# Pre-layernorm residual graph aggregation with weights halving per neighbour rank

A Trainium2 kernel in Tile, and a series of changes to it. Each change is traced through the code, then its result is given.

SP loads `adj` as 64 tiles of [128, 2048] into eight `a_sb` slots; `convert` turns them into bytes, PE transposes them, and `totals`, `suffix` and `clamp` count the neighbours that follow each sub-block. `place` builds a halving exponent v in five PSUM banks; `weigh` makes an F32R `wk` tile from it by `Exp`, and `aggregate` multiplies `wk` with the normalised, projected features `hr` into the "acc" bank. For two (u, k) pairs of the last unit, listed in `QUICK`, VectorE builds the weights instead: `encode` and `cut` form float bit patterns, paired with the scaled copy `low`. After each row group `drain`, `turn_back` and `finish` add the sum to `xr`, which `store` and the last `finish` write out. A Python list scheduler gives every task a time `at` that follows its `needs` and its slot accounting in `places`; the code is emitted in `at` order, no-sync edges keep that order on each compute engine, and Tile supplies semaphores and slots.

## The reference

~~~python
import numpy as np
import jax
import jax.numpy as jnp
def _softmax(x, axis=-1):
    return jax.nn.softmax(x, axis=axis)
def _gelu(x):
    return jax.nn.gelu(x, approximate=True)
def _silu(x):
    return jax.nn.silu(x)
def _sigmoid(x):
    return jax.nn.sigmoid(x)
def _layernorm(x, axis=-1, eps=1e-5):
    m = jnp.mean(x, axis=axis, keepdims=True)
    v = jnp.var(x, axis=axis, keepdims=True)
    return (x - m) / jnp.sqrt(v + eps)
def _scatter_add(tgt, idx, src, axis=0):
    return tgt.at[idx].add(src)
def _segment_sum(src, seg, n):
    return jax.ops.segment_sum(src, seg, n)
kernel_name = 'mk_adj_preln_d1_adj_64_b566e2'
def setup_inputs(seed: int = 0):
    np.random.seed(seed)
    _w = jnp.asarray
    def _rec_inputs():
        import jax
        import jax.numpy as jnp
        _gk = jax.random.key(seed)
        x = -9.806e-05 + 1 * jax.random.normal(jax.random.fold_in(_gk, 1), (4096, 64), jnp.float32)
        _w = (1.0 + jnp.arange(4096, dtype=jnp.float32)) ** -0.5
        _w = _w / _w.mean()
        _pij = jnp.clip(0.00390625 * _w[:, None] * _w[None, :], 0.0, 1.0)
        _a = jax.random.uniform(jax.random.fold_in(_gk, 2), (4096, 4096)) < _pij
        _af = _a.astype(jnp.float32)
        adj = _af
        return x, adj
    x, adj = _rec_inputs()
    def _L0_gnn_setup():
        import jax, jax.numpy as jnp
        import numpy as np
        N, D_IN, D_OUT = (8192, 64, 64)
        MAX_NEIGH = 100
        DECAY = 0.5
        key = jax.random.key(seed)
        k1, k2, k3, k4 = jax.random.split(key, 4)
        stdv = 1.0 / np.sqrt(D_OUT)
        inputs = {'input': jax.random.normal(k1, (N, D_IN), dtype=jnp.float32), 'adj': jax.random.randint(k2, (N, N), 0, 2).astype(jnp.float32), 'weight': jax.random.uniform(k3, (D_IN, D_OUT), minval=-stdv, maxval=stdv, dtype=jnp.float32), 'bias': jax.random.uniform(k4, (D_OUT,), minval=-stdv, maxval=stdv, dtype=jnp.float32)}
        return inputs
    _L0_gnn_all = _L0_gnn_setup()
    _L0_gnn_in = {k: v for k, v in _L0_gnn_all.items() if k in ('weight', 'bias', )}
    del _L0_gnn_all
    return {
        "x": x,
        "adj": adj,
        "L0_gnn_weight": _L0_gnn_in["weight"],
        "L0_gnn_bias": _L0_gnn_in["bias"],
    }
def reference(x, adj, L0_gnn_weight, L0_gnn_bias):
    import jax
    import jax.numpy as jnp
    def _L0_gnn_ref(input, adj, weight, bias):
        import jax, jax.numpy as jnp
        import numpy as np
        N, D_IN, D_OUT = (8192, 64, 64)
        MAX_NEIGH = 100
        DECAY = 0.5
        support = input @ weight
        mask = (adj != 0).astype(support.dtype)
        rank = jnp.cumsum(mask, axis=1)
        deg = rank[:, -1:]
        k = jnp.minimum(deg, float(MAX_NEIGH))
        pos = rank - (deg - k)
        w = mask * jnp.where(pos > 0, DECAY ** (k - pos), 0.0)
        out = w @ support + bias
        return out
    h = jnp.maximum(_layernorm(x, axis=-1), 0.0)
    x = x + _L0_gnn_ref(h, adj, L0_gnn_weight, L0_gnn_bias)
    return x
~~~

## The kernel

This version passes the check below.

~~~python
from contextlib import ExitStack
import concourse.bass as bass
import concourse.tile as tile
from concourse import mybir
from concourse.masks import make_identity
from concourse._compat import with_exitstack
F32 = mybir.dt.float32
F32R = mybir.dt.float32r
BF16 = mybir.dt.bfloat16
F16 = mybir.dt.float16
I8 = mybir.dt.int8
I32 = mybir.dt.int32
U32 = mybir.dt.uint32
U8 = mybir.dt.uint8
AF = mybir.ActivationFunctionType
ALU = mybir.AluOpType
AX = mybir.AxisListType
PE_E, DVE_E, ACT_E, POOL_E = (nc_engine for nc_engine in (
    mybir.EngineType.PE, mybir.EngineType.DVE, mybir.EngineType.Activation, mybir.EngineType.Pool))
MAX_NEIGH = 100
EPS = 1e-5
OFF = 104
SUB = 32
UNIT = 2.0 ** -9
LN2 = 0.6931471805599453
@with_exitstack
def kernel_body(
    ctx: ExitStack,
    tc: tile.TileContext,
    x: bass.AP,
    adj: bass.AP,
    weight: bass.AP,
    bias: bass.AP,
    out: bass.AP,
):
    nc = tc.nc
    P = 128
    N, D = x.shape
    B = N // P
    E = 4
    H = 2
    HB = B // H
    CB = HB // E
    RT = N // P
    HT = RT // H
    TG = 4
    W = TG * P
    G = RT // TG
    UNITS = [(g, c * P * E, n) for g in range(G) for c, n in ((4, 4), (0, 4))]
    U = len(UNITS)
    UT = [(u, tt) for u in range(U) for tt in range(TG)]
    NT = len(UT)
    POS = [sum(UNITS[v][2] for v, _ in UT[:n]) // 2 for n in range(NT + 1)]
    NP = 2 * CB
    QUICK = (U - 1, 0), (U - 1, 4)
    NA = 8
    NV = 5
    NB = 2
    const = ctx.enter_context(tc.tile_pool(name="const", bufs=1))
    setup = ctx.enter_context(tc.tile_pool(name="setup", bufs=1))
    apool = ctx.enter_context(tc.tile_pool(name="apool", bufs=NA))
    bpool = ctx.enter_context(tc.tile_pool(name="bpool", bufs=6))
    mpool = ctx.enter_context(tc.tile_pool(name="mpool", bufs=3))
    wpool = ctx.enter_context(tc.tile_pool(name="wpool", bufs=NP + 4))
    dpool = ctx.enter_context(tc.tile_pool(name="dpool", bufs=2))
    bhpool = ctx.enter_context(tc.tile_pool(name="bhpool", bufs=3))
    opool = ctx.enter_context(tc.tile_pool(name="opool", bufs=1))
    ps_t = ctx.enter_context(tc.tile_pool(name="ps_t", bufs=NB, space=bass.MemoryType.PSUM))
    ps_v = ctx.enter_context(tc.tile_pool(name="ps_v", bufs=NV, space=bass.MemoryType.PSUM))
    ps_a = ctx.enter_context(tc.tile_pool(name="ps_a", bufs=1, space=bass.MemoryType.PSUM))
    adj_v = adj.rearrange("(r p t) n -> p r t n", r=H, t=HT)
    out_v = out.rearrange("(r p t) d -> p r t d", r=H, t=HT)
    tiles = {}
    xt = mpool.tile([P, CB, W, 2], F16, name="mt").rearrange("p c i e -> p (c i e)").bitcast(F32)
    xr = const.tile([P, H, HT, D], F32, name="xr")
    xr_v = x.rearrange("(r p t) d -> p r t d", r=H, t=HT)
    def load(n):
        u, tt = UT[n]
        g, c0, cb = UNITS[u]
        t = g * TG + tt
        tiles[n] = apool.tile([P, N // H], F32, tag="a_sb", name="a_sb")
        nc.sync.dma_start(tiles[n][:, :cb * E * P], adj_v[:, t // HT, t % HT, c0:c0 + cb * E * P])
    def fetch(r):
        nc.sync.dma_start(xr[:, r, :, :], xr_v[:, r, :, :])
    w2 = setup.tile([P, H, D], F32, name="w2")
    bias_sb = const.tile([P, 1], F32, name="bias_sb")
    def load_rest():
        nc.sync.dma_start(bias_sb[:D], bias.rearrange("(d o) -> d o", o=1))
    junk = setup.tile([P, 2 * P], BF16, name="junk")
    nc.vector.memset(junk, 0.0)
    nc.vector.memset(w2, 0.0)
    nc.vector.memset(bias_sb, 0.0)
    for h in range(H):
        nc.scalar.dma_start(w2[h * D:(h + 1) * D, h, :], weight)
    pi = setup.tile([P, 6], I32, name="pi")
    nc.gpsimd.iota(pi[:, 0:1], pattern=[[0, 1]], base=0, channel_multiplier=1)
    bits = setup.tile([P, 5], I32, name="bits")
    for i, b in enumerate((4, 96, 3, 31, 24)):
        nc.gpsimd.memset(bits[:, i:i + 1], b)
    thr, later, excess = {}, {}, {}
    for cb in sorted({cb for g, c0, cb in UNITS}):
        thr[cb] = setup.tile([P, 4, SUB], F32, name=f"thr{cb}")
        later[cb] = const.tile([P, 2, P], F16, name=f"later{cb}")
        excess[cb] = const.tile([P, 1], F32, name=f"excess{cb}")
        nc.gpsimd.memset(thr[cb], 4096.0)
        nc.gpsimd.iota(thr[cb][:, :, 4:4 + 4 * cb].rearrange("p j (a f c) -> p j a f c", f=2, c=4),
                       pattern=[[1, 4]] + [[32, 2]] * (cb == CB) + [[16, 2], [4, 4]], base=0, channel_multiplier=0,
                       allow_small_or_imprecise_dtypes=True)
        nc.gpsimd.memset(thr[cb][:, :, 0:1], -1.0)
    idx = setup.tile([P, 2, 4, SUB], F32, name="idx")
    nc.gpsimd.iota(idx, pattern=[[8, 2], [1, 4], [0, SUB]], base=4, channel_multiplier=0, allow_small_or_imprecise_dtypes=True)
    base = 257 * OFF + 1088 * (OFF - SUB + 1)
    fours = setup.tile([P, 2, 4], F32, name="fours")
    nc.gpsimd.iota(fours[:, 0, :], pattern=[[1, 4]], base=20, channel_multiplier=0, allow_small_or_imprecise_dtypes=True)
    for i, c in enumerate((1088 * UNIT, 2.0 ** 23 * UNIT, base * UNIT // 1, base * UNIT % 1)):
        nc.gpsimd.memset(fours[:, 1, i:i + 1], c)
    lane = setup.tile([P, 4, SUB], F32, name="lane")
    nc.gpsimd.iota(lane, pattern=[[0, 4], [1, SUB]], base=0, channel_multiplier=0, allow_small_or_imprecise_dtypes=True)
    ident = const.tile([P, P], F32, name="ident")
    make_identity(nc, ident)
    less = setup.tile([P, H, D], F32, name="less")
    nc.vector.memset(less, 0.0)
    ones = setup.tile([P, H], F32, name="ones")
    nc.vector.memset(ones, 0.0)
    for h in range(H):
        nc.vector.memset(ones[h * D:(h + 1) * D, h:h + 1], 1.0)
    for h in range(H):
        q = slice(h * D, (h + 1) * D)
        nc.vector.tensor_scalar(less[q, h, :], ident[q, q], -1.0 / D, None, op0=ALU.add)
    tri = const.tile([P, P], F16, name="tri")
    nc.gpsimd.memset(tri, 1.0)
    nc.gpsimd.affine_select(out=tri, in_=tri, compare_op=ALU.is_gt, fill=0.0, base=0,
                            pattern=[[-1, P]], channel_multiplier=1)
    nc.gpsimd.affine_select(out=tri.rearrange("p (b l) -> p b l", l=SUB), in_=tri.rearrange("p (b l) -> p b l", l=SUB),
                            compare_op=ALU.is_ge, fill=0.0, base=SUB - 1, pattern=[[SUB, 4], [0, SUB]], channel_multiplier=-1)
    nc.gpsimd.affine_select(out=tri, in_=tri, compare_op=ALU.not_equal, fill=-float(OFF), base=0,
                            pattern=[[-1, P]], channel_multiplier=1)
    band = const.tile([P, 2 * SUB - 4], F16, name="band")
    nc.gpsimd.memset(band, 0.0)
    for q in range(4):
        nc.gpsimd.memset(band[q * SUB:(q + 1) * SUB, SUB - 4 + q:SUB - 3 + q], 1.0)
    over = setup.tile([P, 1], F16, name="over")
    nc.gpsimd.memset(over, 136.0)
    floor = const.tile([P, 1], F32, name="floor")
    nc.gpsimd.memset(floor, -38.0 * LN2)
    pf = setup.tile([P, 6], F32, name="pf")
    row = pf[:, 4:5]
    where = const.tile([P, 2, P], F16, name="where")
    one = setup.tile([P, 1], F32, name="one")
    used = setup.tile([P, 2], F32, name="used")
    def order_of(cb):
        sub = setup.tile([P, 2], F32, name=f"sub{cb}")
        nc.vector.scalar_tensor_tensor(sub[:, 0:1], pf[:, 1:2], 8.0 if cb == CB else 2.0, pf[:, 3:4], op0=ALU.mult, op1=ALU.add)
        nc.vector.scalar_tensor_tensor(sub[:, 0:1], pf[:, 2:3], 0.125, sub[:, 0:1], op0=ALU.mult, op1=ALU.add)
        nc.vector.tensor_scalar(sub[:, 1:2], sub[:, 0:1], 16.0, None, op0=ALU.add)
        nc.vector.memset(sub[:1, 0:1], 4000.0)
        for f in range(2):
            nc.vector.tensor_scalar(later[cb][:, f, :], thr[cb].rearrange("p j r -> p (j r)"), sub[:, f:f + 1], used[:, f:f + 1],
                                    op0=ALU.is_lt, op1=ALU.mult)
    def constants(n):
        if n == 0:
            nc.vector.tensor_tensor(pi[:, 1:], pi[:, 0:1].to_broadcast([P, 5]), bits, op=ALU.bitwise_and)
            nc.vector.tensor_copy(pf, pi)
            nc.vector.tensor_scalar(used, pf[:, 5:6].to_broadcast([P, 2]), 8.0, None, op0=ALU.is_equal)
            nc.vector.memset(used[:1, 0:1], 1.0)
            nc.vector.tensor_scalar(one, row, 20.0, -1.0, op0=ALU.is_ge, op1=ALU.mult)
        elif n == 1:
            col = setup.tile([P, 5], F32, name="col")
            nc.vector.scalar_tensor_tensor(col[:, :4], fours[:, 0, :], row, fours[:, 1, :], op0=ALU.is_equal, op1=ALU.mult)
            nc.vector.reduce_sum(col[:, 4:5], col[:, 1:4], axis=AX.X)
            fixed = setup.tile([P, 4, SUB], F32, name="fixed")
            nc.vector.tensor_scalar(fixed, lane, col[:, 0:1], col[:, 4:5], op0=ALU.mult, op1=ALU.add)
            row4 = setup.tile([P, 1], F32, name="row4")
            nc.vector.tensor_scalar(row4, row, -4.0, None, op0=ALU.add)
            pick = setup.tile([P, 2, P], F32, name="pick")
            idx_v = idx.rearrange("p a j l -> p a (j l)")
            nc.vector.tensor_scalar(pick, idx_v, row, 2.0 ** -8, op0=ALU.is_equal, op1=ALU.mult)
            nc.vector.scalar_tensor_tensor(pick, idx_v, row4, pick, op0=ALU.is_equal, op1=ALU.add)
            nc.vector.scalar_tensor_tensor(where, pick, 256 * UNIT,
                                           fixed.rearrange("p j l -> p (j l)").unsqueeze(1).to_broadcast([P, 2, P]),
                                           op0=ALU.mult, op1=ALU.add)
    hr = const.tile([P, B, 2, D], F32R, name="hr")
    xs = setup.tile([P, B, D], F32, name="xs")
    sq = xs.rearrange("p (b s) d -> p b (s d)", s=2)
    rx = setup.tile([P, HB, P], F32, name="rx")
    low = {uk: const.tile([P, 2, 2, D], F32, name=f"low{i}") for i, uk in enumerate(QUICK)}
    none = ps_a.tile([P, W], F32, tag="acc", name="none")
    def warm(n):
        for i in range(n):
            nc.tensor.matmul(none[:, :2 * P], junk[:, :P], junk, start=True, stop=True)
    pxs, sqs, ns = {}, {}, {}
    def turn(h, t0):
        pv = pxs[h, t0] = ps_v.tile([P, P, 4], F32, tag="v", name="px")
        for t in range(4):
            nc.tensor.transpose(pv[:D, :, t], xr[:, h, t0 + t, :], ident)
    def turned(h, t0):
        to = xt.rearrange("d (p t) -> d p t", t=HT)[h * D:(h + 1) * D, :, t0:t0 + 4]
        nc.scalar.activation(to, pxs.pop((h, t0))[:D], AF.Copy)
    def center(n):
        pxs[n] = ps_v.tile([P, W], F32, tag="v", name="pc")
        nc.tensor.matmul(pxs[n], less.rearrange("p h d -> p (h d)"), xt[:, n * W:(n + 1) * W], start=True, stop=True)
    def groups(of, n):
        return of[:, 4 * n:4 * n + 4, :].rearrange("p j (c l) -> p c j l", l=SUB)
    def square(n):
        nc.scalar.activation(groups(sq, n), pxs[n].rearrange("p (c j l) -> p c j l", c=4, j=4), AF.Square, scale=D ** -0.5)
    def relu(n):
        nc.scalar.activation(groups(rx, n), pxs.pop(n).rearrange("p (c j l) -> p c j l", c=4, j=4), AF.Relu)
    def spread(n):
        if n == 0:
            pxs["var"] = ps_a.tile([P, W], F32, tag="acc", name="pd")
        for b in range(4 * n, 4 * n + 4):
            nc.tensor.matmul(pxs["var"][:, H * b:H * (b + 1)], sq[:, b, :], ones, start=True, stop=True)
    def root():
        var, ns["y"], ns["t"] = (setup.tile([P, HB, H], F32, name=n) for n in ("var", "y", "t"))
        nc.vector.tensor_scalar(var, pxs.pop("var")[:, :HB * H].rearrange("p (b h) -> p b h", h=H), EPS, 2.0 ** -76, op0=ALU.add, op1=ALU.mult)
        nc.vector.tensor_scalar(ns["y"].bitcast(I32), var.bitcast(I32), 1, None, op0=ALU.logical_shift_right)
        nc.vector.tensor_scalar(ns["y"].bitcast(I32), ns["y"].bitcast(I32), -1.0, 1597463007.0, op0=ALU.mult, op1=ALU.add)
        ns["v"] = var
    def power():
        y, t, v = ns["y"], ns["t"], ns["v"]
        nc.gpsimd.tensor_scalar(v, v, -0.5, None, op0=ALU.mult)
        for i in range(3):
            nc.gpsimd.tensor_tensor(t, y, y, op=ALU.mult)
            nc.gpsimd.tensor_tensor(t, t, v, op=ALU.mult)
            nc.gpsimd.tensor_scalar(t, t, 1.5, None, op0=ALU.add)
            nc.gpsimd.tensor_tensor(y, y, t, op=ALU.mult)
    def support(n):
        pp = pxs["s", n] = ps_v.tile([P, 4, H, D], F32, tag="v", name="pp")
        for b in range(4):
            nc.tensor.matmul(pp[:, b, :, :], rx[:, 4 * n + b, :], w2.rearrange("p h d -> p (h d)"), start=True, stop=True)
    def scale(n):
        nc.vector.tensor_mul(xs.rearrange("p (h b) d -> p b h d", h=H)[:, 4 * n:4 * n + 4, :, :], pxs.pop(("s", n)),
                             ns["y"][:, 4 * n:4 * n + 4, :].unsqueeze(3).to_broadcast([P, 4, H, D]))
    def piece(h, i):
        return slice(h * HB + i * HB // 2, h * HB + (i + 1) * HB // 2)
    def first(h, i):
        nc.scalar.activation(hr[:, piece(h, i), 0, :], xs[:, piece(h, i), :], AF.Copy)
    def second(h, i):
        nc.vector.tensor_sub(hr[:, piece(h, i), 1, :], xs[:, piece(h, i), :], hr[:, piece(h, i), 0, :].bitcast(F32))
    def count(cb):
        r = SUB * cb
        px = pxs["count", cb] = ps_v.tile([P, W], F32, tag="v", name="pn")
        nc.tensor.matmul(px[:, :1], later[cb][:r, 1, :], over[:r], start=True, stop=True)
    def counted(cb):
        nc.vector.tensor_scalar(excess[cb], pxs.pop(("count", cb))[:, :1], one, None, op0=ALU.add)
    codes, masks, words, wts, accs, tots, pts, sums8, behind, vs, signed = {}, {}, {}, {}, {}, {}, {}, {}, {}, {}, (4, 5)
    def convert(n):
        cb = UNITS[UT[n][0]][2]
        m8 = bpool.tile([P, CB * P, E], U8, name="m8")
        m_v, a_v = m8[:, :cb * P, :], tiles.pop(n)[:, :cb * P * E]
        if cb == CB:
            m_v, a_v = m_v.rearrange("p q e -> p e q"), a_v.rearrange("p (e q) -> p e q", e=E)
        else:
            m_v, a_v = m_v.rearrange("p q (a f) -> p a f q", f=2), a_v.rearrange("p (f a q) -> p a f q", f=2, a=2)
        if n in signed:
            nc.scalar.activation(m_v.bitcast(I8), a_v, AF.Sign)
        else:
            nc.vector.tensor_scalar(m_v, a_v, 0.0, 64.0, op0=ALU.not_equal, op1=ALU.add)
        words[n] = m8
    def transpose(n, c0, c1):
        u, tt = UT[n]
        if tt == 0 and c0 == 0:
            masks[u] = mpool.tile([P, CB, W, 2], F16, name="mt")
        if c0 == 0:
            pts[n] = ps_t.tile([P, CB, P], F32, tag="t", name="pt")
        m32 = words[n].rearrange("p q e -> p (q e)").bitcast(F32)
        for c in range(c0, c1):
            nc.tensor.transpose(pts[n][:, c, :], m32[:, c * P:(c + 1) * P], ident)
    def settle(n):
        u, tt = UT[n]
        cb = UNITS[u][2]
        mw = masks[u].rearrange("p c i e -> p c (i e)").bitcast(U32)[:, :cb, tt * P:(tt + 1) * P]
        pt = pts.pop(n).bitcast(U32)[:, :cb, :]
        words.pop(n)
        if n in signed:
            nc.vector.tensor_scalar(mw, pt, 0x01010101, 0x40404040, op0=ALU.bitwise_and, op1=ALU.bitwise_or)
        else:
            nc.vector.tensor_copy(mw, pt)
    def totals(u):
        tot = pts[u, "n"] = ps_t.tile([P, W], F32, tag="t", name="tot")
        for a in range(2):
            for c in range(UNITS[u][2]):
                nc.tensor.matmul(tot[SUB * c:SUB * (c + 1), :], band[:, SUB - 12 - 4 * a:2 * SUB - 12 - 4 * a],
                                 masks[u][:, c, :, a], start=(a == 0), stop=(a == 1), skip_group_check=True)
    def bytes_of(u, f):
        r = SUB * UNITS[u][2]
        if u not in sums8:
            sums8[u] = dpool.tile([P, 2, W], F16, name="sums8")
        return sums8[u][:r, f, :], pts[u, "n"][:r].bitcast(U8).rearrange("p (i f) -> p f i", f=4)[:, 1 + f, :]
    def split(u):
        nc.scalar.activation(*bytes_of(u, 0), AF.Copy)
    def divide(u):
        nc.vector.tensor_copy(*bytes_of(u, 1))
    def halved(u):
        pts.pop((u, "n"))
    def carry(u):
        nc.gpsimd.tensor_copy(sums8[u][:1, 0, :], behind[u - 1][:1, :])
    def suffix(u):
        cb = UNITS[u][2]
        r = SUB * cb
        sums = sums8.pop(u)
        px = pts[u, "s"] = ps_t.tile([P, W], F32, tag="t", name="ps")
        for f in range(2):
            nc.tensor.matmul(px, later[cb][:r, f, :], sums[:r, f, :], start=(f == 0), stop=(f == 1))
    def clamp(u):
        behind[u] = bhpool.tile([P, W], F16, name="behind")
        nc.vector.tensor_scalar(behind[u], pts.pop((u, "s")), excess[UNITS[u][2]], float(MAX_NEIGH), op0=ALU.subtract, op1=ALU.min)
    def place(u, a):
        for j in range(4):
            v = vs[u, 4 * a + j] = ps_v.tile([P, W], F32, tag="v", name="v")
            q = slice(SUB * j, SUB * (j + 1))
            nc.tensor.matmul(v, where[q, a, :], behind[u][q, :], start=True, stop=False, skip_group_check=True)
        for c in range(4):
            for j in range(4):
                q = slice(SUB * j, SUB * (j + 1))
                m = masks[u][q, c, :, a] if UNITS[u][2] == CB else masks[u][q, c % 2, :, c // 2]
                nc.tensor.matmul(vs[u, 4 * a + j][SUB * c:SUB * (c + 1), :], tri[q, q], m, start=False, stop=True,
                                 skip_group_check=True)
    def weigh(u, k):
        wts[u, k] = wpool.tile([P, 2, W], F32R, name="wk")
        nc.scalar.activation(wts[u, k], vs.pop((u, k)).bitcast(U8).rearrange("p (i f) -> p f i", f=4)[:, :2, :], AF.Exp, scale=-LN2, bias=floor)
    def encode(u, k):
        both = apool.tile([P, N // H], F32, tag="a_sb", name="code")
        codes[u, k] = both.rearrange("p (n f i) -> p n f i", n=2, f=2)
        nc.vector.tensor_scalar(codes[u, k][:, 0].bitcast(I32), vs.pop((u, k)).bitcast(U8).rearrange("p (i f) -> p f i", f=4)[:, :2, :],
                                -2.0 ** 23, -100 * 2.0 ** 23, op0=ALU.mult, op1=ALU.max)
    def cut(u, k):
        wts[u, k] = codes[u, k][:, 1]
        nc.vector.tensor_scalar(wts[u, k].bitcast(I32), codes[u, k][:, 0].bitcast(I32), 100 * 2.0 ** 23, None, op0=ALU.add)
    def lower(u, k):
        for s in range(2):
            nc.gpsimd.tensor_scalar(low[u, k][:, s, :, :], hr[:, block(u, k) + 4 * s, :, :].bitcast(F32), 2.0 ** -11, None, op0=ALU.mult)
    def block(u, k):
        return UNITS[u][1] // P + k // 4 * 8 + k % 4
    def aggregate(u, k):
        g, c0, cb = UNITS[u]
        if k == 0 and c0 + cb * E * P == N:
            accs[g] = ps_a.tile([P, W], F32, tag="acc", name="acc")
        wk = wts.pop((u, k))
        for s in range(2):
            parts = low[u, k][:, s, :, :] if (u, k) in QUICK else hr[:, block(u, k) + 4 * s, :, :]
            nc.tensor.matmul(accs[g], parts.rearrange("p s d -> p (s d)"), wk[:, s, :],
                             start=(k == s == 0 and c0 + cb * E * P == N), stop=(c0 == 0 and (k, s) == (2 * cb - 1, 1)))
    sums = {}
    def drain(g, part=None):
        w = W if part is None else W // 2
        sums[g, part] = opool.tile([P, w if part == 1 else W], F32, name="acc_part" if part == 1 else "acc_sb")
        r = slice((part or 0) * w, (part or 0) * w + w)
        if part == 1:
            nc.vector.tensor_scalar(sums[g, part], accs[g][:, r], bias_sb, None, op0=ALU.add)
        else:
            nc.scalar.activation(sums[g, part][:, :w], accs[g][:, r], AF.Identity, bias=bias_sb)
    def turn_back(g, part=None):
        if ("o", g) not in pts:
            pts["o", g] = ps_t.tile([P, TG, 2, D], F32, tag="t", name="po")
        n = TG if part is None else TG // 2
        for tt in range(n):
            nc.tensor.transpose(pts["o", g][:, (part or 0) * n + tt, :, :].rearrange("p s d -> p (s d)"),
                                sums[g, part][:, tt * P:(tt + 1) * P], ident)
    def finish(g, part=None):
        r = slice(0, TG) if part is None else slice(part * TG // 2, (part + 1) * TG // 2)
        t = slice(g * TG % HT + r.start, g * TG % HT + r.stop)
        o = xr[:, g * TG // HT, t, :]
        nc.vector.tensor_add(o, pts["o", g][:, r, 0, :], o)
        nc.vector.tensor_add(o, pts["o", g][:, r, 1, :], o)
        if part is not None:
            (nc.sync if part else nc.scalar).dma_start(out_v[:, g * TG // HT, t, :], o)
    def store(r):
        n = HT - TG if r else HT
        nc.sync.dma_start(out_v[:, r, :n, :], xr[:, r, :n, :])
    tasks, kinds, rounds = {}, {}, {}
    def task(f, args, engine, rank, hold, lag, needs, pool=None):
        kind = engine, f.__name__
        tasks[f.__name__, *args] = f, args, engine, rank, hold, lag, needs, pool
        kinds.setdefault(kind, []).append((f.__name__, *args))
    PE, DVE, ACT, POOL, SP = range(5)
    for r in range(H):
        task(fetch, (r,), SP, -1, 0, 0, [])
    for n in range(NT):
        slot = ("convert", n - NA) if n >= NA else None
        task(load, (n,), SP, n, 0, 0, [slot])
    task(load_rest, (), SP, NA, 0, 0, [("load", NA - 1)])
    for h in (0, 1):
        for t0 in range(0, HT, 4):
            task(turn, (h, t0), PE, -16, 430, 680, [("fetch", h)], ("v", ("turned", h, t0)))
            task(turned, (h, t0), ACT, -16, 480, 640, [("turn", h, t0)])
    for n in range(4):
        task(center, (n,), PE, -11, 860, 1060, [("turned", 1, HT - 4)], ("v", ("relu", n)))
        task(square, (n,), ACT, -16, 490, 640, [("center", n)])
        task(relu, (n,), ACT, -15, 490, 640, [("square", n)])
    supports = [2, 3, 0, 1] if UNITS[0][2] < CB else [0, 1, 2, 3]
    for n in range(4):
        task(spread, (n,), PE, -14, 850, 1050, [("square", n)])
    for i, n in enumerate(supports):
        task(support, (n,), PE, -3.5, 890, 1090, [("relu", n), ("power",)], ("v", ("scale", n)))
        task(scale, (n,), DVE, -20 + 2 * i, 610, 730, [("support", n), ("power",)])
    task(root, (), DVE, -13, 480, 600, [("spread", 3)])
    task(power, (), POOL, -13, 2600, 2700, [("root",)])
    task(constants, (0,), DVE, -20, 800, 850, [])
    task(constants, (1,), DVE, -14, 1700, 1750, [])
    for cb in sorted({cb for g, c0, cb in UNITS}, key=lambda cb: cb != UNITS[0][2]):
        task(order_of, (cb,), DVE, -20, 1000, 1050, [("constants", 0)])
        task(count, (cb,), PE, -9, 120, 300, [("order_of", cb)], ("v", ("counted", cb)))
        task(counted, (cb,), DVE, -9, 160, 250, [("count", cb)])
    pieces = sorted(range(4), key=lambda i: next(u for u, (g, c0, cb) in enumerate(UNITS) if c0 // P <= 8 * i < c0 // P + 4 * cb))
    for n, i in enumerate(pieces):
        task(first, (i // 2, i % 2), ACT, 1 + 4 * n, 520, 650, [("scale", i % 2 * 2 + 1), ("support", supports[-1])])
        task(second, (i // 2, i % 2), DVE, -2 + 4 * n, 610, 740, [("first", i // 2, i % 2)])
    for n, (u, tt) in enumerate(UT):
        at, cb = POS[n], UNITS[u][2]
        full, on_act = cb == CB, n in signed
        task(convert, (n,), ACT if on_act else DVE, at - 17, (2370 if full else 1250) if on_act else 1280 if full else 680,
             (2550 if full else 1430) if on_act else 1450 if full else 850, [("load", n)], ("b", ("transpose", n, cb - 2, cb)))
        for c in range(0, cb, 2):
            task(transpose, (n, c, c + 2), PE, at - 13 + c // 2, 220, 450,
                 [("convert", n)] + ([("place", u - 3, UNITS[u - 3][2] // 2 - 1)] if u > 2 else [("center", 3)] if u == 2 else []), None if c else ("t", ("settle", n)))
        task(settle, (n,), DVE, at - 18, 610 if full else 340, 730 if full else 460, [("transpose", n, cb - 2, cb)])
    for u, (g, c0, cb) in enumerate(UNITS):
        at, full, head = POS[u * TG], cb == CB, c0 + cb * E * P == N
        task(totals, (u,), PE, at - 3, 660 if full else 560, 880 if full else 780, [("settle", u * TG + tt) for tt in range(TG)], ("t", ("halved", u)))
        task(split, (u,), ACT, at - 2.5, 560, 690, [("totals", u)])
        task(divide, (u,), DVE, at - 2.5, 600, 720, [("totals", u)])
        task(halved, (u,), POOL, at - 40, 0, 0, [("split", u), ("divide", u)])
        if not head:
            task(carry, (u,), POOL, at - 2.5, 750, 850, [("split", u), ("clamp", u - 1)])
        task(suffix, (u,), PE, at - 3.5, 450, 670, [("split" if head else "carry", u), ("divide", u)], ("t", ("clamp", u)))
        task(clamp, (u,), DVE, at - 6, 640, 760, [("suffix", u), ("counted", cb)])
        for k in range(2 * cb):
            due = at + k
            if k % 4 == 0:
                task(place, (u, k // 4), PE, due, 800, 920, [("clamp", u), ("constants", 1)], ("v", *(("encode" if (u, k + j) in QUICK else "weigh", u, k + j) for j in range(4))))
            weighs = "weigh"
            piece_of = block(u, k) // (HB // 2)
            if (u, k) in QUICK:
                weighs = "cut"
                task(encode, (u, k), DVE, due - 8, 1150, 1270, [("place", u, k // 4), ("convert", NT - 2)])
                task(cut, (u, k), DVE, due - 8, 650, 770, [("encode", u, k)])
                task(lower, (u, k), POOL, due - 8, 1200, 1300, [("second", piece_of // 2, piece_of % 2)])
            else:
                task(weigh, (u, k), ACT, due + 2.5, 1000, 1130, [("place", u, k // 4)], ("w", ("aggregate", u, k)))
            task(aggregate, (u, k), PE, due + 14, 1720 if (u, k) in QUICK else 480, 1960 if (u, k) in QUICK else 720, [(weighs, u, k), ("lower", u, k) if (u, k) in QUICK else None, ("second", piece_of // 2, piece_of % 2)] +
                 ([("drain", g - 1)] if g and head and k == 0 else []))
        if c0 == 0:
            at = POS[(u + 1) * TG]
            if u < U - 1:
                task(drain, (g,), ACT, at, 560, 620, [("aggregate", u, 2 * cb - 1)] + ([("turn_back", g - 1)] if g else []))
                task(turn_back, (g,), PE, at + 5, 440, 660, [("drain", g)], ("t", ("finish", g)))
                task(finish, (g,), DVE, at + 2, 820, 880, [("turn_back", g)])
            else:
                for part in range(2):
                    task(drain, (g, part), DVE if part else ACT, at, 300, 350, [("aggregate", u, 2 * cb - 1)])
                    task(turn_back, (g, part), PE, at + 5, 220, 440, [("drain", g, part)])
                    task(finish, (g, part), DVE, at + 5, 400, 460, [("turn_back", g, part)])
    for r in range(H):
        task(store, (r,), SP, 1000, 0, 0, [("finish", (r + 1) * G // H - 1 - r), ("load", NT - 1)])
    places = {"v": NV, "t": NB, "b": 6, "w": NP + 4}
    ready = {None: 0}
    free = [1200, 3400, 4000, 5500, 800]
    wait = 60, 150, 600, 60, 0
    landed, taken, order = 0, {p: [] for p in places}, []
    while kinds:
        heads = []
        for kind, keys in kinds.items():
            f, args, engine, rank, hold, lag, needs, pool = tasks[keys[0]]
            if pool:
                needs = needs + (taken[pool[0]] + list(pool[1:]))[:-places[pool[0]]][-len(pool) + 1:]
            if all(r in ready for r in needs):
                heads.append((max([free[engine]] + [ready[r] for r in needs]), rank, engine, kind))
        soon, _, engine, _ = min(heads)
        _, at, kind = min((rank, at, kind) for at, rank, e, kind in heads if e == engine and at <= soon + wait[engine])
        key = kinds[kind].pop(0)
        if not kinds[kind]:
            del kinds[kind]
        f, args, _, _, hold, lag, _, pool = tasks[key]
        if pool:
            taken[pool[0]] += pool[1:]
        if f in (load, fetch):
            lag = max(landed - at, 2450) + (1280 if f is fetch else 620 * UNITS[UT[args[0]][0]][2])
            lag += 1400 if key == ("load", 6) else 0
            landed = at + lag
        ready[key] = at + lag + 60
        free[engine] = at + hold
        order.append((at, len(order), f, args))
    end = 1200
    for at, _, f, args in sorted(order, key=lambda o: o[:2]):
        if f in (turn, spread, support, count, transpose, totals, suffix, place, aggregate):
            if end is not None and at - end > 700:
                warm(int(at - end) // 215)
            end = None if f is spread or end is None else at + tasks[f.__name__, *args][4]
        f(*args)
    last = {}
    for i in nc.cur_bb.bb.instructions:
        if i.engine in (PE_E, DVE_E, ACT_E, POOL_E):
            if i.engine in last:
                tc.add_manual_dep(i, last[i.engine], mybir.DependencyInfo(
                    mybir.DependencyClass.NoSync, mybir.DependencyReason.DATA), reason="program order")
            last[i.engine] = i.name
_INS = ['x', 'adj', 'L0_gnn_weight', 'L0_gnn_bias']
_OUTS = [((4096, 64), 'float32')]
def kernel(**inputs):
    import numpy as _np
    import concourse.bacc as _bacc
    import concourse.tile as _tile
    from concourse import mybir as _mybir
    from concourse.bass_utils import run_bass_kernel_spmd as _run
    nc = _bacc.Bacc("TRN2", target_bir_lowering=False, num_devices=1)
    arrays, args = {}, []
    for name in _INS:
        a = _np.ascontiguousarray(inputs[name])
        arrays[f"in_{name}_dram"] = a
        args.append(nc.dram_tensor(f"in_{name}_dram", a.shape, _mybir.dt.from_np(a.dtype), kind="ExternalInput").ap())
    for i, (shape, dtype) in enumerate(_OUTS):
        dt = _mybir.dt.from_np(_np.dtype(dtype))
        args.append(nc.dram_tensor(f"out_{i}_dram", shape, dt, kind="ExternalOutput").ap())
    with _tile.TileContext(nc) as tc:
        kernel_body(tc, *args)
    r = _run(nc, [arrays], core_ids=[0])
    got = tuple(r.results[0][f"out_{i}_dram"] for i in range(len(_OUTS)))
    return got[0]
~~~

## The check

Each version is built for the chip and then run in the instruction-level simulator with its race detector on. The run must end, and the outputs must be finite and agree with the reference within bounds. A version can fail by a data race (a PSUM bank conflict among them), a semaphore race, a deadlock, NaN or inf, wrong values, a read of memory that it has not written, or a refusal by the build. The simulator fills memory that was never written with NaN and refuses most reads of bytes that still belong to an earlier tile. Tile gives a tile its slot at its first write; tiles of one tag take their slots in the order in which the code first writes them, while other ready work may be reordered; a deadlock over slots is found when the kernel is built.

## Change 1, to the kernel above

~~~diff
--- before.py
+++ after.py
@@ -64,6 +64,7 @@
     wpool = ctx.enter_context(tc.tile_pool(name="wpool", bufs=NP + 4))
     dpool = ctx.enter_context(tc.tile_pool(name="dpool", bufs=2))
     bhpool = ctx.enter_context(tc.tile_pool(name="bhpool", bufs=3))
+    tpool = ctx.enter_context(tc.tile_pool(name="tpool", bufs=1))
     opool = ctx.enter_context(tc.tile_pool(name="opool", bufs=1))
     ps_t = ctx.enter_context(tc.tile_pool(name="ps_t", bufs=NB, space=bass.MemoryType.PSUM))
     ps_v = ctx.enter_context(tc.tile_pool(name="ps_v", bufs=NV, space=bass.MemoryType.PSUM))
@@ -86,7 +87,7 @@
     bias_sb = const.tile([P, 1], F32, name="bias_sb")
     def load_rest():
         nc.sync.dma_start(bias_sb[:D], bias.rearrange("(d o) -> d o", o=1))
-    junk = setup.tile([P, 2 * P], BF16, name="junk")
+    junk = setup.tile([P, W], BF16, name="junk")
     nc.vector.memset(junk, 0.0)
     nc.vector.memset(w2, 0.0)
     nc.vector.memset(bias_sb, 0.0)
@@ -183,11 +184,11 @@
     xs = setup.tile([P, B, D], F32, name="xs")
     sq = xs.rearrange("p (b s) d -> p b (s d)", s=2)
     rx = setup.tile([P, HB, P], F32, name="rx")
-    low = {uk: const.tile([P, 2, 2, D], F32, name=f"low{i}") for i, uk in enumerate(QUICK)}
+    low = {uk: const.tile([P, 2, 2, D], F32R, name=f"low{i}") for i, uk in enumerate(QUICK)}
     none = ps_a.tile([P, W], F32, tag="acc", name="none")
     def warm(n):
         for i in range(n):
-            nc.tensor.matmul(none[:, :2 * P], junk[:, :P], junk, start=True, stop=True)
+            nc.tensor.matmul(none, junk[:, :P], junk, start=True, stop=True)
     pxs, sqs, ns = {}, {}, {}
     def turn(h, t0):
         pv = pxs[h, t0] = ps_v.tile([P, P, 4], F32, tag="v", name="px")
@@ -320,13 +321,12 @@
         wts[u, k] = wpool.tile([P, 2, W], F32R, name="wk")
         nc.scalar.activation(wts[u, k], vs.pop((u, k)).bitcast(U8).rearrange("p (i f) -> p f i", f=4)[:, :2, :], AF.Exp, scale=-LN2, bias=floor)
     def encode(u, k):
-        both = apool.tile([P, N // H], F32, tag="a_sb", name="code")
-        codes[u, k] = both.rearrange("p (n f i) -> p n f i", n=2, f=2)
-        nc.vector.tensor_scalar(codes[u, k][:, 0].bitcast(I32), vs.pop((u, k)).bitcast(U8).rearrange("p (i f) -> p f i", f=4)[:, :2, :],
-                                -2.0 ** 23, -100 * 2.0 ** 23, op0=ALU.mult, op1=ALU.max)
+        codes[u, k] = tpool.tile([P, 2, W], I32, name="code")
+        nc.vector.tensor_scalar(codes[u, k], vs.pop((u, k)).bitcast(U8).rearrange("p (i f) -> p f i", f=4)[:, :2, :],
+                                -2.0 ** 23, 100 * 2.0 ** 23, op0=ALU.mult, op1=ALU.add)
     def cut(u, k):
-        wts[u, k] = codes[u, k][:, 1]
-        nc.vector.tensor_scalar(wts[u, k].bitcast(I32), codes[u, k][:, 0].bitcast(I32), 100 * 2.0 ** 23, None, op0=ALU.add)
+        wts[u, k] = wpool.tile([P, 2, W], F32R, name="wk")
+        nc.vector.tensor_scalar(wts[u, k], codes.pop((u, k)).bitcast(F32), 0.0, None, op0=ALU.max)
     def lower(u, k):
         for s in range(2):
             nc.gpsimd.tensor_scalar(low[u, k][:, s, :, :], hr[:, block(u, k) + 4 * s, :, :].bitcast(F32), 2.0 ** -11, None, op0=ALU.mult)
@@ -433,12 +433,12 @@
             piece_of = block(u, k) // (HB // 2)
             if (u, k) in QUICK:
                 weighs = "cut"
-                task(encode, (u, k), DVE, due - 8, 1150, 1270, [("place", u, k // 4), ("convert", NT - 2)])
-                task(cut, (u, k), DVE, due - 8, 650, 770, [("encode", u, k)])
+                task(encode, (u, k), DVE, due - 8, 1150, 1270, [("place", u, k // 4)], ("c", ("cut", u, k)))
+                task(cut, (u, k), DVE, due - 8, 650, 770, [("encode", u, k)], ("w", ("aggregate", u, k)))
                 task(lower, (u, k), POOL, due - 8, 1200, 1300, [("second", piece_of // 2, piece_of % 2)])
             else:
                 task(weigh, (u, k), ACT, due + 2.5, 1000, 1130, [("place", u, k // 4)], ("w", ("aggregate", u, k)))
-            task(aggregate, (u, k), PE, due + 14, 1720 if (u, k) in QUICK else 480, 1960 if (u, k) in QUICK else 720, [(weighs, u, k), ("lower", u, k) if (u, k) in QUICK else None, ("second", piece_of // 2, piece_of % 2)] +
+            task(aggregate, (u, k), PE, due + 14, 480, 720, [(weighs, u, k), ("lower", u, k) if (u, k) in QUICK else None, ("second", piece_of // 2, piece_of % 2)] +
                  ([("drain", g - 1)] if g and head and k == 0 else []))
         if c0 == 0:
             at = POS[(u + 1) * TG]
@@ -453,7 +453,7 @@
                     task(finish, (g, part), DVE, at + 5, 400, 460, [("turn_back", g, part)])
     for r in range(H):
         task(store, (r,), SP, 1000, 0, 0, [("finish", (r + 1) * G // H - 1 - r), ("load", NT - 1)])
-    places = {"v": NV, "t": NB, "b": 6, "w": NP + 4}
+    places = {"c": 1, "v": NV, "t": NB, "b": 6, "w": NP + 4}
     ready = {None: 0}
     free = [1200, 3400, 4000, 5500, 800]
     wait = 60, 150, 600, 60, 0
@@ -485,7 +485,7 @@
     for at, _, f, args in sorted(order, key=lambda o: o[:2]):
         if f in (turn, spread, support, count, transpose, totals, suffix, place, aggregate):
             if end is not None and at - end > 700:
-                warm(int(at - end) // 215)
+                warm(int(at - end) // 430)
             end = None if f is spread or end is None else at + tasks[f.__name__, *args][4]
         f(*args)
     last = {}
~~~

The change gives `encode` a one-slot `tpool`, folds the offset into it, has `cut` clamp into an F32R `wk` tile, types `low` as F32R and widens `junk`. Two things are to be checked: whether all SBUF pools, with `tpool` and the wider `junk`, fit in a partition, and whether `cut`'s maximum over codes read as F32 gives zero for every negative code.

A tile is padded to 32 bytes in a partition, and a pool takes `bufs` times the largest tile of each tag. `const` then needs 28,640 bytes, 16,384 of them `hr` and 8,192 `xr`. `setup` needs 22,752, with `junk` grown from 512 to 1,024. `apool` adds 8 × 8,192, `bpool` 6 × 2,048, `mpool` 3 × 8,192, `wpool` 12 × 4,096, `dpool` 2 × 2,048 and `bhpool` 3 × 1,024, in all 210,112.

The Trainium skill's page "SBUF — State Buffer" leaves 224 − 16 = 208 KiB, 212,992 bytes, so at most 2,880 remain for `tpool`. Its tile `tpool.tile([P, 2, W], I32, name="code")` is 1,024 × 4 = 4,096 bytes. It does not fit, even before `opool` asks for 3,072.

At the second place the code is (100 − v) · 2^23 for a byte v, so its mantissa bits are zero. Above v = 100 the F32 reading is a negative power of two, or −inf at v = 101, and the maximum with 0.0 is zero. The clamp is right, but the build cannot place `tpool`.

Verdict: the build refuses it.

Result: the version was refused by the build.

~~~text
ValueError: Not enough space for pool "tpool" with 4 kb per partition, max_allocated=0 in MemoryType.SB. There was 2.65625 kb per partition left
  Pool allocated at kernel.py:67
  line 516, in kernel: kernel_body(tc, *args)
~~~

## Change 2, to the kernel above

~~~diff
--- before.py
+++ after.py
@@ -183,7 +183,7 @@
     xs = setup.tile([P, B, D], F32, name="xs")
     sq = xs.rearrange("p (b s) d -> p b (s d)", s=2)
     rx = setup.tile([P, HB, P], F32, name="rx")
-    low = {uk: const.tile([P, 2, 2, D], F32, name=f"low{i}") for i, uk in enumerate(QUICK)}
+    low = {uk: const.tile([P, 2, 2, D], F32R, name=f"low{i}") for i, uk in enumerate(QUICK)}
     none = ps_a.tile([P, W], F32, tag="acc", name="none")
     def warm(n):
         for i in range(n):
@@ -320,13 +320,12 @@
         wts[u, k] = wpool.tile([P, 2, W], F32R, name="wk")
         nc.scalar.activation(wts[u, k], vs.pop((u, k)).bitcast(U8).rearrange("p (i f) -> p f i", f=4)[:, :2, :], AF.Exp, scale=-LN2, bias=floor)
     def encode(u, k):
-        both = apool.tile([P, N // H], F32, tag="a_sb", name="code")
-        codes[u, k] = both.rearrange("p (n f i) -> p n f i", n=2, f=2)
-        nc.vector.tensor_scalar(codes[u, k][:, 0].bitcast(I32), vs.pop((u, k)).bitcast(U8).rearrange("p (i f) -> p f i", f=4)[:, :2, :],
-                                -2.0 ** 23, -100 * 2.0 ** 23, op0=ALU.mult, op1=ALU.max)
+        codes[u, k] = apool.tile([P, N // H], F32, tag="a_sb", name="code").bitcast(I32)[:, :2 * W].rearrange("p (f i) -> p f i", f=2)
+        nc.vector.tensor_scalar(codes[u, k], vs.pop((u, k)).bitcast(U8).rearrange("p (i f) -> p f i", f=4)[:, :2, :],
+                                -2.0 ** 23, 100 * 2.0 ** 23, op0=ALU.mult, op1=ALU.add)
     def cut(u, k):
-        wts[u, k] = codes[u, k][:, 1]
-        nc.vector.tensor_scalar(wts[u, k].bitcast(I32), codes[u, k][:, 0].bitcast(I32), 100 * 2.0 ** 23, None, op0=ALU.add)
+        wts[u, k] = wpool.tile([P, 2, W], F32R, name="wk")
+        nc.vector.tensor_scalar(wts[u, k], codes.pop((u, k)).bitcast(F32), 0.0, None, op0=ALU.max)
     def lower(u, k):
         for s in range(2):
             nc.gpsimd.tensor_scalar(low[u, k][:, s, :, :], hr[:, block(u, k) + 4 * s, :, :].bitcast(F32), 2.0 ** -11, None, op0=ALU.mult)
@@ -434,11 +433,11 @@
             if (u, k) in QUICK:
                 weighs = "cut"
                 task(encode, (u, k), DVE, due - 8, 1150, 1270, [("place", u, k // 4), ("convert", NT - 2)])
-                task(cut, (u, k), DVE, due - 8, 650, 770, [("encode", u, k)])
+                task(cut, (u, k), DVE, due - 8, 650, 770, [("encode", u, k)], ("w", ("aggregate", u, k)))
                 task(lower, (u, k), POOL, due - 8, 1200, 1300, [("second", piece_of // 2, piece_of % 2)])
             else:
                 task(weigh, (u, k), ACT, due + 2.5, 1000, 1130, [("place", u, k // 4)], ("w", ("aggregate", u, k)))
-            task(aggregate, (u, k), PE, due + 14, 1720 if (u, k) in QUICK else 480, 1960 if (u, k) in QUICK else 720, [(weighs, u, k), ("lower", u, k) if (u, k) in QUICK else None, ("second", piece_of // 2, piece_of % 2)] +
+            task(aggregate, (u, k), PE, due + 14, 480, 720, [(weighs, u, k), ("lower", u, k) if (u, k) in QUICK else None, ("second", piece_of // 2, piece_of % 2)] +
                  ([("drain", g - 1)] if g and head and k == 0 else []))
         if c0 == 0:
             at = POS[(u + 1) * TG]
@@ -453,7 +452,7 @@
                     task(finish, (g, part), DVE, at + 5, 400, 460, [("turn_back", g, part)])
     for r in range(H):
         task(store, (r,), SP, 1000, 0, 0, [("finish", (r + 1) * G // H - 1 - r), ("load", NT - 1)])
-    places = {"v": NV, "t": NB, "b": 6, "w": NP + 4}
+    places = {"c": 1, "v": NV, "t": NB, "b": 6, "w": NP + 4}
     ready = {None: 0}
     free = [1200, 3400, 4000, 5500, 800]
     wait = 60, 150, 600, 60, 0
@@ -485,7 +484,7 @@
     for at, _, f, args in sorted(order, key=lambda o: o[:2]):
         if f in (turn, spread, support, count, transpose, totals, suffix, place, aggregate):
             if end is not None and at - end > 700:
-                warm(int(at - end) // 215)
+                warm(int(at - end) // 430)
             end = None if f is spread or end is None else at + tasks[f.__name__, *args][4]
         f(*args)
     last = {}
~~~

The change folds the offset into `encode`, lets `cut` clamp the codes into an F32R `wk` tile, types `low` as F32R and halves the `warm` count. Two things are to be checked: whether negative integer codes, read as F32 by `cut`, all clamp to zero, and whether the order of `wk` first writes by `weigh` and `cut` always leaves a slot that an earlier `aggregate` frees.

`encode` writes (100 − v) · 2^23 for a byte v from 0 to 255. The values run from −155 · 2^23 to 100 · 2^23, exact in fp32 and inside int32. Their low 23 bits are zero, so no F32 reading is a NaN: v = 100 gives 0.0, v = 101 gives −inf, larger v a negative power of two. `ALU.max` with 0.0 zeroes them all. The rest are 2^(−27−v), and the 2^−11 in `low` brings them to the 2^(−38−v) of `weigh`; `low` and `wk` are both F32R.

`wpool` has 12 slots for 128 `wk` tiles. `weigh` and `cut` both pass `("w", ("aggregate", u, k))`, so entry i needs the `aggregate` of entry i − 12. The first `cut` follows `place(15, 0)`, whose "v" accounting needs `weigh(14, 6)`. Entries 0 to 118 therefore stand in (u, k) order, the order of the aggregates, and entry 127 looks back only to 115. Emission follows `at`, so if j is the highest entry emitted, every `aggregate` up to j − 12 stands earlier, and at most 12 tiles are live.

Verdict: it passes the check.

Result: the version passed the check.

## Change 3, on top of change 2

~~~diff
--- before.py
+++ after.py
@@ -64,6 +64,7 @@
     wpool = ctx.enter_context(tc.tile_pool(name="wpool", bufs=NP + 4))
     dpool = ctx.enter_context(tc.tile_pool(name="dpool", bufs=2))
     bhpool = ctx.enter_context(tc.tile_pool(name="bhpool", bufs=3))
+    tpool = ctx.enter_context(tc.tile_pool(name="tpool", bufs=1))
     opool = ctx.enter_context(tc.tile_pool(name="opool", bufs=1))
     ps_t = ctx.enter_context(tc.tile_pool(name="ps_t", bufs=NB, space=bass.MemoryType.PSUM))
     ps_v = ctx.enter_context(tc.tile_pool(name="ps_v", bufs=NV, space=bass.MemoryType.PSUM))
@@ -187,7 +188,7 @@
     none = ps_a.tile([P, W], F32, tag="acc", name="none")
     def warm(n):
         for i in range(n):
-            nc.tensor.matmul(none[:, :2 * P], junk[:, :P], junk, start=True, stop=True)
+            nc.tensor.matmul(none, junk[:, :P], junk, start=True, stop=True)
     pxs, sqs, ns = {}, {}, {}
     def turn(h, t0):
         pv = pxs[h, t0] = ps_v.tile([P, P, 4], F32, tag="v", name="px")
@@ -320,7 +321,7 @@
         wts[u, k] = wpool.tile([P, 2, W], F32R, name="wk")
         nc.scalar.activation(wts[u, k], vs.pop((u, k)).bitcast(U8).rearrange("p (i f) -> p f i", f=4)[:, :2, :], AF.Exp, scale=-LN2, bias=floor)
     def encode(u, k):
-        codes[u, k] = apool.tile([P, N // H], F32, tag="a_sb", name="code").bitcast(I32)[:, :2 * W].rearrange("p (f i) -> p f i", f=2)
+        codes[u, k] = tpool.tile([P, 2, W], I32, name="code")
         nc.vector.tensor_scalar(codes[u, k], vs.pop((u, k)).bitcast(U8).rearrange("p (i f) -> p f i", f=4)[:, :2, :],
                                 -2.0 ** 23, 100 * 2.0 ** 23, op0=ALU.mult, op1=ALU.add)
     def cut(u, k):
@@ -432,7 +433,7 @@
             piece_of = block(u, k) // (HB // 2)
             if (u, k) in QUICK:
                 weighs = "cut"
-                task(encode, (u, k), DVE, due - 8, 1150, 1270, [("place", u, k // 4), ("convert", NT - 2)])
+                task(encode, (u, k), DVE, due - 8, 1150, 1270, [("place", u, k // 4)], ("c", ("cut", u, k)))
                 task(cut, (u, k), DVE, due - 8, 650, 770, [("encode", u, k)], ("w", ("aggregate", u, k)))
                 task(lower, (u, k), POOL, due - 8, 1200, 1300, [("second", piece_of // 2, piece_of % 2)])
             else:
~~~

The change moves `code` from `apool` to a one-slot `tpool`, replaces the need on `convert` by the "c" accounting, and lets `warm` write all of `none`. Two things are to be checked: whether `code`'s single slot fits in SBUF and is released by `cut` before the next `encode`, and whether the moving operand `junk` has as many columns as the output `none`.

`encode` passes `("c", ("cut", u, k))` with one place, so the second `encode` needs `cut(15, 0)`, the last reader of the first `code`: the release is in order. The size is not. The pools before `tpool` sum to 209,600 of about 212,800 usable bytes in a partition, and the roughly 3,200 left cannot hold a `code` of 2 × 512 × 4 = 4,096. That is a fault, but a pool's size is known only when its tiles have all been drawn, after the task loop; the shapes of a matmul are checked while that loop traces it.

`junk` is still `setup.tile([P, 2 * P], BF16, name="junk")`, 256 columns, while `none` is `[P, W]`, 512 columns. A matmul yields one output column per moving column, so `nc.tensor.matmul(none, junk[:, :P], junk, start=True, stop=True)` names 512 outputs for 256 inputs.

The call is reached. `end` starts at 1200, and the first PE task, `turn(0, 0)`, waits for `fetch(0)` at 800 + 2450 + 1280 + 60 = 4590. The gap of 3390 gives `warm(7)` ahead of every other PE instruction, and the first of the seven is refused.

Verdict: the build refuses it.

Result: the version was refused by the build.

~~~text
AssertionError: matmul output free dimension mismatch: expected 256 (rhs free dimension), but got 512
  line 516, in kernel: kernel_body(tc, *args)
  line 488, in kernel_body: warm(int(at - end) // 430)
  line 191, in warm: nc.tensor.matmul(none, junk[:, :P], junk, start=True, stop=True)
~~~

## Change 4, on top of change 2

~~~diff
--- before.py
+++ after.py
@@ -64,6 +64,7 @@
     wpool = ctx.enter_context(tc.tile_pool(name="wpool", bufs=NP + 4))
     dpool = ctx.enter_context(tc.tile_pool(name="dpool", bufs=2))
     bhpool = ctx.enter_context(tc.tile_pool(name="bhpool", bufs=3))
+    tpool = ctx.enter_context(tc.tile_pool(name="tpool", bufs=1))
     opool = ctx.enter_context(tc.tile_pool(name="opool", bufs=1))
     ps_t = ctx.enter_context(tc.tile_pool(name="ps_t", bufs=NB, space=bass.MemoryType.PSUM))
     ps_v = ctx.enter_context(tc.tile_pool(name="ps_v", bufs=NV, space=bass.MemoryType.PSUM))
@@ -86,7 +87,7 @@
     bias_sb = const.tile([P, 1], F32, name="bias_sb")
     def load_rest():
         nc.sync.dma_start(bias_sb[:D], bias.rearrange("(d o) -> d o", o=1))
-    junk = setup.tile([P, 2 * P], BF16, name="junk")
+    junk = setup.tile([P, W], BF16, name="junk")
     nc.vector.memset(junk, 0.0)
     nc.vector.memset(w2, 0.0)
     nc.vector.memset(bias_sb, 0.0)
@@ -187,7 +188,7 @@
     none = ps_a.tile([P, W], F32, tag="acc", name="none")
     def warm(n):
         for i in range(n):
-            nc.tensor.matmul(none[:, :2 * P], junk[:, :P], junk, start=True, stop=True)
+            nc.tensor.matmul(none, junk[:, :P], junk, start=True, stop=True)
     pxs, sqs, ns = {}, {}, {}
     def turn(h, t0):
         pv = pxs[h, t0] = ps_v.tile([P, P, 4], F32, tag="v", name="px")
@@ -432,7 +433,7 @@
             piece_of = block(u, k) // (HB // 2)
             if (u, k) in QUICK:
                 weighs = "cut"
-                task(encode, (u, k), DVE, due - 8, 1150, 1270, [("place", u, k // 4), ("convert", NT - 2)])
+                task(encode, (u, k), DVE, due - 8, 1150, 1270, [("place", u, k // 4)], ("c", ("cut", u, k)))
                 task(cut, (u, k), DVE, due - 8, 650, 770, [("encode", u, k)], ("w", ("aggregate", u, k)))
                 task(lower, (u, k), POOL, due - 8, 1200, 1300, [("second", piece_of // 2, piece_of % 2)])
             else:
~~~

The change opens `tpool`, widens `junk` and `warm`'s output to `W` columns, and replaces `encode`'s need on `convert` by the "c" accounting, while `code` stays in `apool`. Two things are to be checked: whether an `a_sb` slot is sure to come free for each `code` without the named `convert`, and whether SBUF has room for the wider `junk`.

The "a_sb" tag has 8 slots for 64 loads and 2 codes. `encode(15, 0)` needs `place(15, 0)`, which needs `clamp(15)`, then `suffix(15)`, `totals(15)` and `settle(60)` to `settle(63)`. Each `settle` needs its `transpose`, which needs its `convert`. So `convert(63)` already precedes either `code`, and all 64 loaded tiles have been read by then. The named `convert` added nothing, and the two codes find free slots.

`junk` is now 512 columns, equal to `none`, at 1,024 bytes in a partition. With tiles padded to 32 bytes, `const` takes 28,640 and `setup` 22,752. `apool` takes 65,536, `bpool` 12,288, `mpool` 24,576, `wpool` 49,152, `dpool` 4,096 and `bhpool` 3,072: 210,112 in all. `tpool` draws no tile and takes nothing.

The Trainium skill's page "SBUF — State Buffer" allows 208 KiB, 212,992 bytes, so at most 2,880 remain. `opool` holds "acc_sb" of 512 × 4 and "acc_part" of 256 × 4 bytes, 3,072. The 512 bytes added to `junk` leave it without room.

Verdict: the build refuses it.

Result: the version was refused by the build.

~~~text
ValueError: Not enough space for pool "opool" with 3 kb per partition, max_allocated=0 in MemoryType.SB. There was 2.65625 kb per partition left
  Pool allocated at kernel.py:68
  line 516, in kernel: kernel_body(tc, *args)
~~~

## Change 5, on top of change 2

~~~diff
--- before.py
+++ after.py
@@ -86,7 +86,7 @@
     bias_sb = const.tile([P, 1], F32, name="bias_sb")
     def load_rest():
         nc.sync.dma_start(bias_sb[:D], bias.rearrange("(d o) -> d o", o=1))
-    junk = setup.tile([P, 2 * P], BF16, name="junk")
+    junk = setup.tile([P, W], BF16, name="junk")
     nc.vector.memset(junk, 0.0)
     nc.vector.memset(w2, 0.0)
     nc.vector.memset(bias_sb, 0.0)
@@ -187,7 +187,7 @@
     none = ps_a.tile([P, W], F32, tag="acc", name="none")
     def warm(n):
         for i in range(n):
-            nc.tensor.matmul(none[:, :2 * P], junk[:, :P], junk, start=True, stop=True)
+            nc.tensor.matmul(none, junk[:, :P], junk, start=True, stop=True)
     pxs, sqs, ns = {}, {}, {}
     def turn(h, t0):
         pv = pxs[h, t0] = ps_v.tile([P, P, 4], F32, tag="v", name="px")
@@ -452,7 +452,7 @@
                     task(finish, (g, part), DVE, at + 5, 400, 460, [("turn_back", g, part)])
     for r in range(H):
         task(store, (r,), SP, 1000, 0, 0, [("finish", (r + 1) * G // H - 1 - r), ("load", NT - 1)])
-    places = {"c": 1, "v": NV, "t": NB, "b": 6, "w": NP + 4}
+    places = {"v": NV, "t": NB, "b": 6, "w": NP + 4}
     ready = {None: 0}
     free = [1200, 3400, 4000, 5500, 800]
     wait = 60, 150, 600, 60, 0
@@ -484,7 +484,7 @@
     for at, _, f, args in sorted(order, key=lambda o: o[:2]):
         if f in (turn, spread, support, count, transpose, totals, suffix, place, aggregate):
             if end is not None and at - end > 700:
-                warm(int(at - end) // 430)
+                warm(int(at - end) // 215)
             end = None if f is spread or end is None else at + tasks[f.__name__, *args][4]
         f(*args)
     last = {}
~~~

The change widens `junk` to `W` columns, lets `warm` write all of `none`, restores the divisor 215 and drops the "c" entry from `places`. Two things are to be checked: whether the wider `junk` matches `none` and still fits in SBUF beside the other pools, and whether every `warm` write to `none` precedes the first write of the next "acc" tile.

`junk` becomes `[P, W]`, 512 moving columns, and `none` is `[P, W]` in F32, 2 KiB or one PSUM bank, so the shapes of the `warm` matmul agree. In SBUF `junk` now takes 1,024 bytes of a partition instead of 512. With every tile padded to 32 bytes, `setup` comes to 22,752 and `const` to 28,640. `apool` at 8 × 8,192, `bpool` at 6 × 2,048, `mpool` at 3 × 8,192, `wpool` at 12 × 4,096, `dpool` at 2 × 2,048 and `bhpool` at 3 × 1,024 bring the sum to 210,112.

By the Trainium skill's page "SBUF — State Buffer", 224 KiB less the 16 KiB scratch is 212,992 bytes, which leaves at most 2,880. `opool`, the last SBUF pool, needs 2,048 for "acc_sb" and 1,024 for "acc_part", 3,072 together. It does not fit.

The second place holds: `end = None if f is spread or end is None` stops `warm` from the first `spread` on, and that `spread` is what first writes the next "acc" tile, "pd". No task names "c". The build still has no space for `opool`.

Verdict: the build refuses it.

Result: the version was refused by the build.

~~~text
ValueError: Not enough space for pool "opool" with 3 kb per partition, max_allocated=0 in MemoryType.SB. There was 2.65625 kb per partition left
  Pool allocated at kernel.py:67
  line 515, in kernel: kernel_body(tc, *args)
~~~

## Change 6, to the kernel above

~~~diff
--- before.py
+++ after.py
@@ -338,8 +338,7 @@
             accs[g] = ps_a.tile([P, W], F32, tag="acc", name="acc")
         wk = wts.pop((u, k))
         for s in range(2):
-            parts = low[u, k][:, s, :, :] if (u, k) in QUICK else hr[:, block(u, k) + 4 * s, :, :]
-            nc.tensor.matmul(accs[g], parts.rearrange("p s d -> p (s d)"), wk[:, s, :],
+            nc.tensor.matmul(accs[g], hr[:, block(u, k) + 4 * s, :, :].rearrange("p s d -> p (s d)"), wk[:, s, :],
                              start=(k == s == 0 and c0 + cb * E * P == N), stop=(c0 == 0 and (k, s) == (2 * cb - 1, 1)))
     sums = {}
     def drain(g, part=None):
@@ -368,9 +367,30 @@
     def store(r):
         n = HT - TG if r else HT
         nc.sync.dma_start(out_v[:, r, :n, :], xr[:, r, :n, :])
-    tasks, kinds, rounds = {}, {}, {}
+    shift = {"aggregate": 56.5, "carry": -33, "center": -22.5, "clamp": -3, "constants": 17.5, "convert": 38.5, "drain": -32.5,
+             "finish": -27, "first": -5.5, "order_of": -3, "place": 1, "power": -38.5, "relu": 13, "root": 21, "scale": 32.5,
+             "second": 66, "settle": -19.5, "split": -26, "spread": -11.5, "square": 8.5, "suffix": 15.5, "support": 28.5,
+             "totals": -2.5, "transpose": 1, "turn": 15, "turn_back": 55, "turned": 13.5, "weigh": 17.5}
+    own = {
+           "aggregate": {(0, 0): 6, (0, 1): 10, (0, 2): -1, (0, 4): -11, (0, 5): 21, (0, 6): -8, (0, 7): -1, (1, 0): -1, (1, 1): -1, (1, 3): 7, (1, 4): -8, (1, 5): -1},
+           "carry": {(1,): -20}, "center": {(0,): 26, (1,): 62, (2,): 2, (3,): 1}, "clamp": {(0,): -2, (1,): 8, (2,): -1},
+           "constants": {(0,): 5, (1,): -2},
+           "convert": {(10,): -1, (11,): -16, (12,): -10, (13,): 12, (14,): -15, (15,): 12, (2,): 20, (3,): -8, (4,): -31, (7,): -6, (8,): -7, (9,): 2},
+           "count": {(2,): 1, (4,): -10}, "counted": {(2,): -18, (4,): -19},
+           "first": {(0, 0): -2, (0, 1): 19, (1, 0): -2, (1, 1): -9}, "order_of": {(2,): 4},
+           "place": {(1, 0): 2, (1, 1): -8, (2, 0): 16}, "relu": {(0,): 24, (1,): 1, (3,): 2}, "root": {(): -17},
+           "scale": {(1,): 12, (2,): 1, (3,): -5}, "second": {(0, 0): -2, (0, 1): -12, (1, 0): -5},
+           "settle": {(0,): 5, (1,): -8, (10,): 5, (11,): 15, (12,): 4, (13,): 1, (14,): 21, (2,): -5, (3,): -8, (4,): 8, (5,): -4, (6,): -1, (7,): 24, (8,): 5, (9,): -2},
+           "split": {(1,): 6, (2,): 2}, "spread": {(0,): -5, (1,): 1, (2,): 4, (3,): 1}, "square": {(0,): 2, (1,): 10, (2,): 4},
+           "suffix": {(0,): -8, (1,): 20}, "support": {(0,): 5, (2,): -3, (3,): 8}, "totals": {(0,): 14, (1,): -8},
+           "transpose": {(0, 2, 4): 4, (1, 0, 2): -3, (1, 2, 4): -6, (10, 0, 2): -7, (10, 2, 4): -6, (11, 0, 2): 16, (11, 2, 4): 5, (12, 0, 2): 8, (12, 2, 4): -5, (13, 0, 2): 8, (13, 2, 4): 4, (14, 0, 2): -1, (14, 2, 4): -8, (2, 0, 2): -11, (3, 0, 2): -2, (3, 2, 4): -4, (4, 0, 2): 26, (4, 2, 4): 19, (5, 0, 2): 6, (5, 2, 4): -3, (6, 0, 2): 4, (6, 2, 4): 14, (7, 0, 2): 14, (7, 2, 4): -1, (8, 0, 2): 4, (9, 2, 4): -6},
+           "turn": {(0, 0): -2, (0, 12): 5, (0, 4): 5, (0, 8): 16, (1, 0): -10, (1, 12): -9, (1, 4): -8, (1, 8): 6},
+           "turned": {(0, 12): 12, (0, 4): -4, (1, 0): 4, (1, 12): 16, (1, 8): 8},
+           "weigh": {(0, 0): 11, (0, 1): -2, (0, 2): -4, (0, 3): -1, (0, 4): 8, (0, 6): 3, (0, 7): -1, (1, 0): -6, (1, 2): -18, (1, 3): 8, (1, 4): 4, (1, 6): -8}}
+    tasks, kinds = {}, {}
     def task(f, args, engine, rank, hold, lag, needs, pool=None):
         kind = engine, f.__name__
+        rank += shift.get(f.__name__, 0) + own.get(f.__name__, {}).get(args, 0)
         tasks[f.__name__, *args] = f, args, engine, rank, hold, lag, needs, pool
         kinds.setdefault(kind, []).append((f.__name__, *args))
     PE, DVE, ACT, POOL, SP = range(5)
~~~

The change makes `aggregate` take `hr` as the stationary operand for every block and adds the `shift` and `own` tables to the task ranks. Two things are to be checked: whether `hr` agrees in dtype and scale with the weights that `cut` makes for the `QUICK` blocks, and whether the re-ranked order still lets every pool slot be released before its next first write.

`hr` is `const.tile([P, B, 2, D], F32R, name="hr")`. For an ordinary block `wk` is `wpool.tile([P, 2, W], F32R, name="wk")`, the same dtype. For the `QUICK` blocks (15, 0) and (15, 4), `cut` sets `wts[u, k] = codes[u, k][:, 1]`, a view of `both`, an `apool` tile in F32; its I32 bitcast is only for the write. `low`, also F32, was its partner. Now `aggregate(15, 0)` pairs an F32R stationary operand with an F32 moving one. A matmul with a 32-bit operand needs both of one dtype, so the call is refused when it is traced.

The scale is wrong as well. `cut` gives 2^(−27−v) where `weigh` gives 2^(−38−v), and `low` carried the missing 2^−11, so these two pairs would count 2048 times too much. The dtype check comes first, because values exist only in a run.

At the second place, `rank` enters only the choice among heads whose `needs`, the slot releases from `places` included, are all in `ready`. Emission is by `at`, so no first write is moved ahead of a release that its `needs` or its slot accounting in `places` names. The refusal comes from `aggregate` alone.

Verdict: the build refuses it.

Result: the version was refused by the build.

~~~text
AssertionError: matmul: lhsT has dtype dt.float32r and rhs dt.float32; when either input is float32 or float32r both must have the same dtype (the compiler back end fails NEFF generation with NCC_IBIR034 "Mixing of 32-bit and non-32-bit Matmult inputs not supported"); tensor_copy one operand into a tile of the other's dtype
  line 536, in kernel: kernel_body(tc, *args)
  line 510, in kernel_body: f(*args)
  line 341, in aggregate: nc.tensor.matmul(accs[g], hr[:, block(u, k) + 4 * s, :, :].rearrange("p s d -> p (s d)"), wk[:, s, :],
~~~
